# A change to a kernel

A Trainium2 kernel in raw Bass. Each change is traced through the code before it is run; then its result is given, and at the end why.

## The inputs

The reference program's inputs, by name, type and shape:

~~~text
L0_attn_x: float32 [4, 1024, 128]
L0_attn_c_attn_w: float32 [384, 128]
L0_attn_c_attn_b: float32 [384]
L0_attn_q2l_w: float32 [32, 8]
L0_attn_q2l_b: float32 [32]
L0_attn_kv2l_w: float32 [32, 8]
L0_attn_kv2l_b: float32 [32]
L0_attn_l2o_w: float32 [8, 32]
L0_attn_l2o_b: float32 [8]
L0_attn_wqk_w: float32 [32, 32]
L0_attn_wqk_b: float32 [32]
L0_attn_cproj_w: float32 [128, 128]
L0_attn_cproj_b: float32 [128]
L0_ffn_router_w: float32 [8, 128]
L0_ffn_w1: float32 [8, 128, 256]
L0_ffn_w2: float32 [8, 256, 128]
L0_c: float32 [4, 128]
L0_wmod: float32 [128, 768]
L1_attn_norm_w: float32 [128]
L1_attn_W1: float32 [128, 128]
L1_attn_W2: float32 [128, 128]
L1_attn_Wlast: float32 [128, 128]
L1_attn_conv_w: float32 [128, 3]
L1_attn_conv_b: float32 [128]
L1_attn_A: float32 [64]
L1_attn_Bw: float32 [64, 128]
L1_attn_Bb: float32 [64]
L1_attn_Cw: float32 [128, 64]
L1_attn_Cb: float32 [128]
L1_attn_Dw: float32 [128, 128]
L1_attn_Db: float32 [128]
L1_attn_dw: float32 [64, 128]
L1_attn_db: float32 [64]
L1_ffn_gate_weight: float32 [8, 128]
L1_ffn_W1: float32 [8, 128, 512]
L1_ffn_b1: float32 [8, 512]
L1_ffn_W2: float32 [8, 512, 128]
L1_ffn_b2: float32 [8, 128]
L1_ffn_Ws1: float32 [128, 512]
L1_ffn_bs1: float32 [512]
L1_ffn_Ws2: float32 [512, 128]
L1_ffn_bs2: float32 [128]
L1_c: float32 [4, 128]
L1_wmod: float32 [128, 768]
L2_attn_W_qkv: float32 [128, 3072]
L2_attn_W_out: float32 [1024, 128]
L2_ffn_W_fc: float32 [512, 128]
L2_ffn_W_proj: float32 [128, 512]
L2_c: float32 [4, 128]
L2_wmod: float32 [128, 768]
L3_attn_Wq: float32 [1024, 128]
L3_attn_Wk: float32 [256, 128]
L3_attn_Wv: float32 [256, 128]
L3_attn_Wo: float32 [128, 1024]
L3_ffn_weight: float32 [128, 128]
L3_ffn_aux_weight1: float32 [128, 128]
L3_ffn_aux_weight2: float32 [128, 128]
L3_ffn_bias: float32 [128]
L3_c: float32 [4, 128]
L3_wmod: float32 [128, 768]
~~~

## The kernel

This version passes the check below. Parts that the changes do not touch are left out, as marked.

~~~python
from contextlib import ExitStack
import numpy as np
import concourse.bass as bass
from concourse import mybir
F32, BF16, I32, U32, F32R = (mybir.dt.float32, mybir.dt.bfloat16, mybir.dt.int32, mybir.dt.uint32,
                             mybir.dt.float32r)
ALU, ACT, AX = mybir.AluOpType, mybir.ActivationFunctionType, mybir.AxisListType.X
ds = bass.ds
P = 128
B, T, C = 4, 1024, 128
NT = T // P
NTILES = B * NT
CHUNK = 512
NCH = T // CHUNK
LAYERS = 4
DEBUG = False
# ... lines 17 to 24 left out
class Ctx(dict):
    def __getattr__(self, name):
        return self[name]
def open_sb(nc, ctx, t, **shapes):
    for name, (shape, dt) in shapes.items():
        t[name] = ctx.enter_context(nc.sbuf_tensor(name, shape, dt))
def open_sems(nc, ctx, t, prefix, names):
    for n in names.split():
        t[n] = ctx.enter_context(nc.semaphore(prefix + n))
        t.finished.append(t[n])
# ... lines 35 to 38 left out
def await_loads(eng, t, names):
    for sem, count in {str(t.loads[n][0]): t.loads[n] for n in names.split()}.values():
        eng.wait_ge(sem, count)
APART = {}
def wait_apart(eng, sem, value):
# ... lines 44 to 55 stand in the diff
    ln_vector_scale(nc, dve, t, b)
def ln_vector_stats(nc, t, b):
    for j in range(NT):
        nc.vector.bn_stats(t.ln_st[:, j, :], t.x[:, ds(b * NT + j, 1), :]).then_inc(t.ln_stats, 1)
def ln_vector_aggregate(nc, dve, t, b):
    wait_apart(dve, t.ln_stats, b * NT + NT)
    for j in range(NT):
        nc.vector.bn_aggr(t.ln_mv[:, j, :], t.ln_st[:, j, :]).then_inc(t.ln_aggr, 1)
def ln_vector_scale(nc, dve, t, b):
    dve.wait_ge(t.ln_rstd, b + 1)
    for j in range(NT):
        nc.vector.tensor_scalar(t.xn[:, j, :], t.x[:, ds(b * NT + j, 1), :], t.ln_mv[:, j, 0:1],
                                t.ln_rs[:, j:j + 1], ALU.subtract, ALU.mult).then_inc(t.ln_xn, 1)
def ln_pool_rstd(nc, pool, t, b):
    wait_apart(pool, t.ln_aggr, b * NT + NT)
    nc.gpsimd.tensor_scalar(t.ln_ve[:, :], t.ln_mv[:, :, 1], LN_EPS, None, ALU.add).then_inc(t.ln_eps, 1)
    pool.wait_ge(t.ln_eps, b + 1)
    nc.gpsimd.tensor_tensor(t.ln_rs[:, :], t.ln_ve[:, :], t.minus_half[:, 0:NT], ALU.pow).then_inc(t.ln_rstd, 1)
# ... lines 74 to 77 left out
        mm = nc.tensor.transpose(t.ps_t[j // 4][:, (j % 4) * P:(j % 4 + 1) * P], t.xn[:, j, :], t.ident[:, :])
# ... lines 79 to 86 left out
def setup(nc, t, dram, weights):
    with ExitStack() as ctx:
        open_sb(nc, ctx, t, cT=([P, LAYERS * B], F32), sil=([P, LAYERS * B], F32),
                wmod=([P, LAYERS, 6 * C], F32), sil_rep=([P, LAYERS * B, P], F32),
                g_sign=([P, 2 * C], F32), g_abs=([P, 2 * C], F32))
        open_sems(nc, ctx, t, "setup_", "c_loaded wmod_loaded sil_done rep_done const_done id_zero id_done "
                  "mod_ps rows_ps mod_done sign_done abs_done rows_done")
        with nc.Block() as block:
            @block.sync
            def _(sp):
                sp.dma_start(t.cT[:, :], dram["cT"]).then_inc(t.c_loaded, 16)
                sp.dma_start(t.wmod[:, :, :], dram["wmod"].rearrange("l p n -> p l n")).then_inc(t.wmod_loaded, 16)
                sp.dma_start(t.x[:, :, :], dram["x"].rearrange("(n p) c -> p n c", p=P)).then_inc(t.x_loaded, 16)
                for name, dst, src in weights:
                    sp.dma_start(dst, src).then_inc(t.loads[name][0], 16)
                if DEBUG:
                    await_loads(sp, t, " ".join(name for name, _, _ in weights))
                    sp.wait_ge(t.x_loaded, 16)
# ... lines 105 to 116 left out
            def _(act):
                act.wait_ge(t.c_loaded, 16)
                nc.scalar.activation(t.sil[:, :], t.cT[:, :], ACT.Silu).then_inc(t.sil_done, 1)
# ... lines 120 to 140 left out
            def _(dve):
# ... lines 142 to 151 left out
                for n in range(LAYERS * B):
# ... lines 153 to 167 left out
                    dve.wait_ge(t.abs_done, n + 1)
# ... lines 169 to 175 stand in the diff
    UNITS_OF = [[unit for unit in UNIT_AT if n % shared == 0 or unit[0] == "q"] for n in range(B * groups)]
# ... lines 177 to 180 left out
    SLOTS = 4
# ... lines 182 to 187 left out
    NTC = len(turns)
# ... lines 189 to 195 stand in the diff
            "sc" + tag: ([P, SLOTS, H, T], F32), "pT" + tag: ([P, 2, NT * H, 2 * P], F32),
            "oT" + tag: ([P, groups * T], F32), "mask" + tag: ([P, CHUNK], F32),
            "low" + tag: ([P, SLOTS * H], F32), "low0" + tag: ([P, SLOTS * H], F32),
            "rsum" + tag: ([P, SLOTS * H], F32), "rinv" + tag: ([P, SLOTS * H], F32),
# ... lines 200 to 206 stand in the diff
        TURNED, VALUES, MISC = t.ps_t, t.ps_o[0], t.ps_o[1]
# ... lines 208 to 230 left out
        with nc.Block() as block:
            @block.sync
            def _(sp):
                sp.sem_inc(t.unit_done, 1)
# ... lines 235 to 240 stand in the diff
                pool.wait_ge(t.mask_zero, 1)
# ... lines 242 to 249 stand in the diff
                    n, kind, c = u
# ... lines 251 to 358 left out
            def _(dve):
# ... lines 360 to 399 left out
                def residual(b, i):
# ... lines 401 to 406 left out
                    dve.wait_ge(t.x_done, b * NT + (i + 1))
                def start():
                    dve.sem_inc(t.ev_done, EV0)
# ... lines 410 to 416 stand in the diff
                        unit(u, ps)
                    dve.wait_ge(t.mask_here, 1)
# ... lines 419 to 421 left out
                def group(n, g, side, first, last, next_b):
                    more = not last or next_b is not None
                    for s in range(NT):
# ... lines 425 to 438 left out
                        if next_b is not None and not last:
                            if s == 1:
                                ln_vector_stats(nc, t, next_b)
                            elif s == 2:
# ... lines 443 to 448 stand in the diff
                    take_output(n, groups - 1, PAIRS - 1)
# ... lines 450 to 505 left out
def compose_latent(nc, t):
    H = 4
    with ExitStack() as ctx:
        open_sb(nc, ctx, t, rep=([P, H + 1, P], F32))
        open_sems(nc, ctx, t, "lat_", "products_done rep_done bias_done rot_done sums_done const_ready")
        with nc.Block() as block:
# ... lines 512 to 541 left out
            def _(pe):
# ... lines 543 to 555 left out
                pe.wait_ge(t.loads["w_out0"][0], 1)
                nc.tensor.matmul(t.ps_o[1][:, 0:8], t.rot[:, :], t.lat_b[:, 0:8], start=True, stop=True)
                nc.tensor.matmul(t.ps_t[1][:, 0:C], t.rep[:, H, :], t.cprojT[:, :], start=True, stop=False)
# ... lines 559 to 565 stand in the diff
    UNITS_AT = {s: (2 * s - 4, 2 * s - 3) for s in range(2, NT)}
# ... lines 567 to 577 left out
    def split(s):
        tr = turns_of[s]
        cut = (len(tr) + 1) // 2
        return tr[:cut], UNITS_AT.get(s, ())[0:1], tr[cut:], UNITS_AT.get(s, ())[1:2]
    ring = []
    for s in range(NT):
        early, u0, late, u1 = split(s)
        ring += [("turn", c) for c in early] + [("unit", u) for u in u0] + [("turn", c) for c in late] + [("unit", u) for u in u1]
# ... lines 586 to 602 stand in the diff
        RING, VALUES = (t.ps_t[0], t.ps_t[1], t.ps_o[1]), t.ps_o[0]
# ... lines 604 to 636 left out
        with nc.Block() as block:
# ... lines 638 to 763 left out
            def _(dve):
# ... lines 765 to 800 left out
                def norm_ahead(b, c):
                    dve.wait_ge(t.ln_tr, b * NCH + (c + 1))
                    nc.vector.tensor_scalar(t.hT[:, c * CHUNK:(c + 1) * CHUNK], VALUES[:, :],
                                            t.modT[:, ds(b + CA * B, 1)], t.modT[:, ds(b + SA * B, 1)], ALU.mult, ALU.add)\
# ... lines 805 to 818 stand in the diff
                    dve.sem_inc(t.ev_done, EV0)
                    dve.sem_inc(t.pv_done, PV0)
                    dve.sem_inc(t.oR_done, OR0)
# ... lines 822 to 830 left out
                def group(n, g, side, first, last, next_b):
                    more = not last or next_b is not None
                    for s in range(NT):
# ... lines 834 to 851 left out
                        if next_b is not None and not last:
                            if s == 1:
                                ln_vector_stats(nc, t, next_b)
                            elif s == 2:
# ... lines 856 to 861 stand in the diff
# ... lines 862 to 923 left out
            def _(pool):
# ... lines 925 to 947 left out
                def group(n, g, side, first, last, next_b):
                    more = not last or next_b is not None
                    for s in range(NT):
# ... lines 951 to 954 left out
                        for u in UNITS_AT.get(s, ()) if more else ():
# ... lines 956 to 961 stand in the diff
def experts_tensor(nc, pe, t, b, w1, w2, hT, nf, units, extra=None, between=None, follows=False):
# ... lines 963 to 990 left out
def experts_scalar(nc, act, t, b, nf, units, func, bias, between=None, follows=False):
# ... lines 992 to 1001 left out
def experts_vector(nc, dve, t, b, units, weight, layer, ne, between=None):
# ... lines 1003 to 1024 left out
def ffn_residual(nc, dve, t, b, c, layer):
    k = b * NCH + (c + 1)
    nc.vector.tensor_tensor(t.acc[:, :, :], t.acc[:, :, :],
                            t.gate_rows[:, ds(b + layer * B, 1), C:2 * C].to_broadcast([P, 4, C]), ALU.mult)\
        .then_inc(t.gated_done, 1)
    dve.wait_ge(t.gated_done, k)
# ... lines 1031 to 1056 stand in the diff
                    pe.wait_ge(t.hT_ready, b * NCH + NCH)
# ... lines 1058 to 1061 left out
                def between(b):
                    def at(u):
                        if u == 4:
                            pe.wait_ge(t.lg_done, b)
                            ln_tensor_transpose(nc, pe, t, b)
                        elif u == 7:
                            route(b)
                    return at
# ... lines 1070 to 1078 left out
            def _(dve):
                def modulate(b):
                    ln_vector_modulate(nc, dve, t, b, 0, CB, SB,
                                       [t.f0_hT[:, b % 2, c * CHUNK:(c + 1) * CHUNK] for c in range(NCH)])
# ... lines 1083 to 1120 left out
                def between(b):
                    def at(u):
# ... lines 1123 to 1135 stand in the diff
                    act.wait_ge(t.step, b * STEP + 1)
                    nc.scalar.activation(t.eg[:, :], t.gap[:, :], ACT.Exp).then_inc(t.exp_done, 1)
                def between(b):
                    def at(u):
                        if u == 11:
                            gap_weight(b)
                    return at
                gap_weight(0)
                for b in range(B):
                    experts_scalar(nc, act, t, b, NF, units, ACT.Gelu, lambda e, f: 0.0,
# ... lines 1146 to 1157 stand in the diff
                s_w1=([P, 3, C], F32), s_w2=([P, C], F32), s_wl=([P, B, C], F32), s_negA=([P, 4], F32),
# ... lines 1159 to 1164 left out
        S, OO, TT = t.ps_s, t.ps_oo, t.ps_tt
        def half(a):
            return slice(a * H, (a + 1) * H)
        with nc.Block() as block:
            @block.scalar
            def _(act):
# ... lines 1171 to 1184 left out
                def normalise(b):
                    act.wait_ge(t.rr_done, b + 1)
                    if b:
# ... lines 1188 to 1194 stand in the diff
                        act.wait_ge(t.tr_done, 2 * b + c + 1)
# ... lines 1196 to 1251 left out
            def _(pool):
                await_loads(pool, t, "WlT")
                def deviation(b):
                    j = slice(b * NT, (b + 1) * NT)
                    pool.wait_ge(t.ln_aggr, (b + 1) * NT)
                    nc.gpsimd.tensor_scalar(t.s_ve[:, j], t.s_mv[:, j, 1], LN_EPS, None, ALU.add).then_inc(t.ln_eps, 1)
                    pool.wait_ge(t.ln_eps, b + 1)
                    nc.gpsimd.tensor_tensor(t.s_rs[:, j], t.s_ve[:, j], t.minus_half[:, 0:NT], ALU.pow).then_inc(t.ln_rstd, 1)
# ... lines 1260 to 1265 left out
                def modulate(b):
                    h = t.s_h[:, b * NT:(b + 1) * NT, :]
                    pool.wait_ge(t.ln_scaled, (b + 1) * NT)
                    nc.gpsimd.tensor_tensor(h, h, t.ca_rows[:, b:b + 1, :].to_broadcast([P, NT, C]), ALU.mult)\
                        .then_inc(t.scaled_p, 1)
                    pool.wait_ge(t.scaled_p, b - 1)
                    nc.gpsimd.tensor_tensor(h, h, t.sa_rows[:, b:b + 1, :].to_broadcast([P, NT, C]), ALU.add)\
                        .then_inc(t.h_p, 1)
                def carry(b):
# ... lines 1275 to 1277 left out
                    nc.gpsimd.tensor_tensor(h, h, t.gate_rows[:, b + B:b + B + 1, 0:C].to_broadcast([P, NT, C]), ALU.mult)\
# ... lines 1279 to 1285 stand in the diff
                root(0)
# ... lines 1287 to 1293 left out
                carry(1)
# ... lines 1295 to 1300 stand in the diff
                def columns(c):
                    return slice(c * CHUNK, (c + 1) * CHUNK)
                def turn(b):
                    if b == 2:
                        pe.wait_ge(t.bev_done, 1)
                    for j in range(NT):
                        if j % 4 == 0:
# ... lines 1308 to 1314 stand in the diff
                    if b:
# ... lines 1316 to 1389 left out
            def _(dve):
                await_loads(dve, t, "conv_rows norm_w Avec Cb Db W1T W2T")
                def statistics(b):
                    for r in range(b * NT, (b + 1) * NT):
                        nc.vector.bn_stats(t.s_st[:, r, :], t.x[:, r, :]).then_inc(t.ln_stats, 1)
                    dve.wait_ge(t.ln_stats, (b + 1) * NT)
                    for r in range(b * NT, (b + 1) * NT):
                        nc.vector.bn_aggr(t.s_mv[:, r, :], t.s_st[:, r, :]).then_inc(t.ln_aggr, 1)
                def scale(b):
                    dve.wait_ge(t.ln_rstd, b + 1)
                    for j in range(NT):
                        r = b * NT + j
                        nc.vector.tensor_scalar(t.s_h[:, r, :], t.x[:, r, :], t.s_mv[:, r, 0:1], t.s_rs[:, r:r + 1],
# ... lines 1403 to 1410 stand in the diff
                def negative_abs(p):
# ... lines 1412 to 1446 left out
                def residual(p):
                    for a in range(2):
                        b = 2 * p + a
                        x = t.x[:, b * NT:(b + 1) * NT, :]
                        dve.wait_ge(t.last_done, b + 1)
# ... lines 1452 to 1463 stand in the diff
                nc.vector.tensor_scalar(t.s_w2[:, :], t.W2T[:, :], t.norm_w[:, 0:1], None, ALU.mult).then_inc(t.w_done, 1)
                nc.vector.memset(t.s_xnT[:, :, 0:2], 0.0).then_inc(t.const_done, 1)
# ... lines 1466 to 1483 left out
                negative_abs(1)
# ... lines 1485 to 1494 stand in the diff
    NC = B * NCH
# ... lines 1496 to 1498 left out
    PIECES = 2 * NC * NF
# ... lines 1500 to 1505 stand in the diff
                cnt=([P, 2], F32), flag=([P, E8 * NTILES], F32), rank=([P, E8 * NTILES], F32),
# ... lines 1507 to 1511 left out
        with nc.Block("experts") as block:
# ... lines 1513 to 1626 left out
            def _(dve):
# ... lines 1628 to 1632 left out
                def modulate(b):
                    ln_vector_modulate(nc, dve, t, b, 1, CB, SB, [t.g_hT[:, b * T + c * CHUNK:b * T + (c + 1) * CHUNK]
                                                                  for c in range(NCH)])
                def scores(b):
# ... lines 1637 to 1643 stand in the diff
                        ln_vector_aggregate(nc, dve, t, b + 1)
# ... lines 1645 to 1715 left out
                for u, (c, e) in enumerate(units):
# ... lines 1717 to 1719 left out
                    for j in range(4):
                        k = 4 * c + j
                        if e > 1:
                            dve.wait_ge(t.acc_done, (u - 1) * 4 + (j + 1))
                        nc.vector.scalar_tensor_tensor(out=t.acc[:, j, :], in0=t.ps_y[u % 2][:, j * C:(j + 1) * C],
                                                       scalar=t.gate[:, k, e:e + 1], in1=t.acc[:, j, :],
# ... lines 1726 to 1731 stand in the diff
            def _(act):
# ... lines 1733 to 1750 left out
                experts_scalar(nc, act, t, 0, NF, units, ACT.Gelu_apprx_tanh,
# ... lines 1752 to 1770 stand in the diff
            @block.tensor
            def _(pe):
# ... lines 1773 to 1790 left out
                for b in range(B):
# ... lines 1792 to 1796 left out
                    for c in range(NCH):
# ... lines 1798 to 1803 stand in the diff
                    ln_scalar_modulate(nc, act, t, b, 2, CB, SB, [t.f2_hT[:, b % 2, c * CHUNK:(c + 1) * CHUNK] for c in range(NCH)])
# ... lines 1805 to 1812 stand in the diff
                            act.wait_ge(t.x_done, (b - 2) * NCH + (c + 1))
# ... lines 1814 to 1817 left out
            def _(dve):
# ... lines 1819 to 1840 left out
                def gate(b, c):
                    dve.wait_ge(t.fires, b * NCH * FIRES + (SEQ_STEPS - 1) * NCH + c + 1)
                    n = b + 2 * B
                    nc.vector.scalar_tensor_tensor(out=t.f2_s[:, c, :, :], in0=t.f2_s[:, c, :, :], scalar=1.0 / SEQ_STEPS,
                                                   in1=t.gate_rows[:, n:n + 1, C:2 * C].to_broadcast([P, 4, C]),
                                                   op0=ALU.mult, op1=ALU.mult).then_inc(t.gated_done, 1)
                def add(b, c):
# ... lines 1848 to 1860 stand in the diff
# ... lines 1861 to 1866 left out
# ... lines 1867 to 1887 stand in the diff
            def _(sp):
                for b in range(B):
                    sp.wait_ge(t.x_done, b * NCH + NCH)
                    sp.dma_start(out.rearrange("(b n p) c -> p b n c", p=P, n=NT)[:, ds(b, 1), :, :],
                                 t.x[:, ds(b * NT, NT), :].unsqueeze(1)).then_inc(t.stored, 16)
                sp.wait_ge(t.stored, 16 * B)
# ... lines 1894 to 1931 left out
            def _(dve):
# ... lines 1933 to 1938 left out
                def gate(b, c):
                    dve.wait_ge(t.tanh_done, b * NCH + (c + 1))
                    n = b + 3 * B
                    nc.vector.tensor_tensor(t.f3_o[:, c, :, :], t.f3_o[:, c, :, :],
                                            t.gate_rows[:, n:n + 1, C:2 * C].to_broadcast([P, 4, C]), ALU.mult).then_inc(t.gated_done, 1)
                def add(b, c):
# ... lines 1945 to 1951 stand in the diff
# ... lines 1952 to 1956 left out
                    for step in (gate, add):
                        for c in range(NCH):
# ... lines 1959 to 1965 stand in the diff
    ("gwT", [P, EXPERTS]), ("b1_cols", [P, 9 * 4]), ("b2_rows", [9, C]),
]
LATENT = [
    ("wqk_bd", [P, P]), ("wqk_b", [P, 1]), ("cos", [P, T]), ("sin", [P, T]),
]
FACTORS = [
# ... lines 1972 to 1975 left out
EXPERTS1 = [
    ("f1_w1", [P, 9, 512]), ("f1_w2", [P, 9, 4, C]),
    ("W1T", [P, C]), ("W2T", [P, C]), ("WlT", [P, C]), ("BwT", [P, 64]), ("CwT", [P, C]), ("DwT", [P, C]),
    ("dwT", [P, 64]), ("conv_rows", [P, 3 * C]), ("conv_b", [P, 1]), ("norm_w", [P, 1]), ("Avec", [P, 1]), ("Bb", [P, 1]),
    ("Cb", [P, 1]), ("Db", [P, 1]), ("db", [P, 1]),
]
# ... lines 1982 to 1986 left out
def open_weights(nc, ctx, t, dram, label, group):
    loads = []
    landed = ctx.enter_context(nc.semaphore(label + "_loaded"))
    t.finished.append(landed)
    for name, shape in group:
        open_sb(nc, ctx, t, **{name: (shape, F32)})
        t.loads[name] = (landed, 16 * len(group))
        dst = t[name]
        src = dram[name]
        if name in ROW_VECTORS:
# ... lines 1997 to 2023 stand in the diff
            loads += open_weights(nc, early, t, dram, "experts0", EXPERTS0)
            with ExitStack() as latent:
# ... lines 2026 to 2030 left out
                with ExitStack() as composing:
                    loads = open_weights(nc, composing, t, dram, "factors", FACTORS) + loads
# ... lines 2033 to 2063 stand in the diff
                def _(sp):
                    await_loads(sp, t, " ".join(name for name, _, _ in loads))
                    sp.dma_start(out.rearrange("(n p) c -> p n c", p=P), t.x[:, :, :]).then_inc(t.x_out, 16)
                    sp.wait_ge(t.x_out, 16)
# ... lines 2068 to 2138 left out
    dram = {k: nc.dram_tensor("in_" + k, list(v.shape), F32, kind="ExternalInput").ap() for k, v in arrays.items()}
# ... lines 2140 to 2149 left out
~~~

## The check

Each version is built for the chip and then run in the instruction-level simulator with its race detector on. The run must end, and the outputs must be finite and agree with the reference within bounds. A version can fail by a data race, a semaphore race, a deadlock, NaN or inf, wrong values, a read of memory that it has not written, or a refusal by the build. The simulator fills memory that was never written with NaN and refuses most reads of bytes that still belong to an earlier tile.

## Change 1, to the kernel above

~~~diff
--- before.py
+++ after.py
@@ -44,12 +44,19 @@
     eng.wait_ge(sem, value)
     eng.sem_inc(APART["sem"], 1)
 LN_SEMS = "ln_stats ln_aggr ln_eps ln_rstd ln_xn ln_tr hT_ready"
-def open_ln(nc, ctx, t, tag):
-    open_sb(nc, ctx, t, **{
-        "ln_st" + tag: ([P, NT, 6], F32), "ln_mv" + tag: ([P, NT, 2], F32), "ln_ve" + tag: ([P, NT], F32),
-        "ln_rs" + tag: ([P, NT], F32), "xn" + tag: ([P, NT, C], F32)})
-    for n in ("ln_st", "ln_mv", "ln_ve", "ln_rs", "xn"):
-        t[n] = t[n + tag]
+LN_TILES = "ln_st ln_mv ln_ve ln_rs xn"
+def open_norm(nc, ctx, t, prefix):
+    ahead = Ctx({n: t[n] for n in ("x", "minus_half", "finished") + tuple(LN_TILES.split())})
+    open_sems(nc, ctx, ahead, prefix, LN_SEMS)
+    return ahead
+def used_up(t, loads, stages, norm):
+    needed = [t.loads[n][0] for n in loads.split()] + [norm[s][n] for s in stages.split() for n in LN_SEMS.split()] + [t.x_out]
+    used = [sem for sem in t.finished if all(sem is not other for other in needed)]
+    t.finished[:] = needed
+    return used
+def adopt_norm(t, norm):
+    for n in LN_SEMS.split():
+        t[n] = norm[n]
 def ln_vector_normalise(nc, dve, t, b):
     ln_vector_stats(nc, t, b)
     ln_vector_aggregate(nc, dve, t, b)
@@ -169,7 +176,7 @@
                     nc.vector.scalar_tensor_tensor(out=t.gate_rows[:, n, :], in0=t.g_abs[:, :], scalar=0.25,
                                                    in1=t.g_sign[:, :], op0=ALU.max, op1=ALU.mult)\
                         .then_inc(t.rows_done, 1)
-def paired_attention(nc, t, layer, groups, w_dram, shared):
+def paired_attention(nc, t, layer, groups, w_dram, shared, norm, ahead, loads):
     H, D = 2, 64
     PAIRS = NT // 2
     UNIT_AT = {("k", 0): 2, ("q", 0): 3, ("v", 0): 4, ("k", 1): 5, ("q", 1): 6, ("v", 1): 7}
@@ -189,7 +196,7 @@
     def at(n, i):
         return (n, i) if i < NT else (n + 1, i - NT)
     with ExitStack() as ctx:
-        open_ln(nc, ctx, t, tag)
+        adopt_norm(t, norm)
         open_sb(nc, ctx, t, **{
             "hT" + tag: ([P, T], F32), "wbuf" + tag: ([P, 3 * C], F32),
             "qT" + tag: ([P, 2, T], F32), "kT" + tag: ([P, 2, T], F32), "vv" + tag: ([P, 2, NT, C], F32),
@@ -200,7 +207,7 @@
             "att_out" + tag: ([P, C], F32), "table_in" + tag: ([P, 1], F32)})
         for n in "hT wbuf qT kT vv sc pT oT mask low low0 rsum rinv att_out table_in".split():
             t[n] = t[n + tag]
-        open_sems(nc, ctx, t, f"att{layer}_", LN_SEMS + " w_here unit_done kq_read v_read table_here mask_zero mask_here "
+        open_sems(nc, ctx, t, f"att{layer}_", "w_here unit_done kq_read v_read table_here mask_zero mask_here "
                   "qk_done ev_done exp_done tr_done copied pv_done rinv_done norm_done o_done "
                   "out_done scaled_done x_done")
         SCORES = [[t.ps_s[slot][:, h * CHUNK:(h + 1) * CHUNK] for h in range(H)] for slot in range(2)]
@@ -235,6 +242,9 @@
                 for n in range(B * groups):
                     sp.wait_ge(t.unit_done, (MADE[last_unit(n - 1)] if n else 0) + 1)
                     sp.dma_start(t.wbuf[:, :], w_dram[n % groups, :, :]).then_inc(t.w_here, 16)
+                    if n == 0:
+                        for name, dst, src in loads:
+                            sp.dma_start(dst, src).then_inc(t.loads[name][0], 16)
             @block.gpsimd
             def _(pool):
                 nc.gpsimd.memset(t.mask[:, :], 0.0).then_inc(t.mask_zero, 1)
@@ -242,8 +252,9 @@
                 nc.gpsimd.affine_select(out=t.mask[:, CHUNK - P:CHUNK], in_=t.mask[:, CHUNK - P:CHUNK],
                                         compare_op=ALU.is_ge, fill=MASKED, base=0, pattern=[[-1, P]],
                                         channel_multiplier=1).then_inc(t.mask_here, 1)
-                with pool.Fori(0, B) as b:
+                for b in range(1, B):
                     ln_pool_rstd(nc, pool, t, b)
+                ln_pool_rstd(nc, pool, ahead, 0)
             @block.tensor
             def _(pe):
                 def unit(u, ps):
@@ -410,7 +421,6 @@
                     dve.sem_inc(t.o_done, O0)
                     dve.sem_inc(t.pv_done, PV0)
                     dve.sem_inc(t.scaled_done, SC0)
-                    ln_vector_normalise(nc, dve, t, 0)
                     ln_vector_modulate(nc, dve, t, 0, layer, CA, SA,
                                        [t.hT[:, c * CHUNK:(c + 1) * CHUNK] for c in range(NCH)])
                     for u, ps in first_units():
@@ -443,6 +453,13 @@
                                 ln_vector_aggregate(nc, dve, t, next_b)
                             elif s == 4:
                                 ln_vector_scale(nc, dve, t, next_b)
+                        elif n == B * groups - 2:
+                            if s == 1:
+                                ln_vector_stats(nc, ahead, 0)
+                            elif s == 2:
+                                ln_vector_aggregate(nc, dve, ahead, 0)
+                            elif s == 4:
+                                ln_vector_scale(nc, dve, ahead, 0)
                 def finish(b, next_b):
                     n = b * groups + (groups - 1)
                     take_output(n, groups - 1, PAIRS - 2)
@@ -559,7 +576,7 @@
                 for g in range(H):
                     mm = nc.tensor.matmul(t.ps_t[1][:, 0:C], t.rep[:, g, :], t.w_out[0][:, g, :], start=False, stop=(g == H - 1))
                 mm.then_inc(t.sums_done, 1)
-def latent_attention(nc, t):
+def latent_attention(nc, t, norm, ahead):
     H, D, G = 4, LATENT_DIM, 4
     UNITS = [(kind, c) for c in range(NCH) for kind in ("q", "rq", "k", "rk", "w", "v")]
     NU = len(UNITS)
@@ -586,17 +603,17 @@
     place = {entry: k for k, entry in enumerate(ring)}
     assert len(ring) % 3 == 0
     with ExitStack() as ctx:
-        open_ln(nc, ctx, t, tag)
+        adopt_norm(t, norm)
         open_sb(nc, ctx, t, **{
             "hT" + tag: ([P, T], F32), "qT" + tag: ([P, 2, T], F32), "kT" + tag: ([P, 2, T], F32),
             "vv" + tag: ([P, 2, NT, C], F32), "sc" + tag: ([P, H, ROOM * P], F32), "pT" + tag: ([P, NT * H, P], F32),
             "oT" + tag: ([P, G * T], F32), "mask" + tag: ([P, CHUNK], F32), "rope" + tag: ([P, 4, CHUNK], F32),
             "low" + tag: ([P, 4 * H], F32), "low0" + tag: ([P, 4 * H], F32),
-            "rsum" + tag: ([P, 4 * H], F32), "rinv" + tag: ([P, 2 * H], F32), "oR" + tag: ([P, 2, 2 * P], F32),
+            "rsum" + tag: ([P, 4 * H], F32), "rinv" + tag: ([P, 2 * H], F32), "oR" + tag: ([P, 2, 2 * P], F32), "att_out" + tag: ([P, C], F32),
             "table_in" + tag: ([P, 1], F32)})
-        for n in "hT qT kT vv sc pT oT mask rope low low0 rsum rinv oR table_in".split():
+        for n in "hT qT kT vv sc pT oT mask rope low low0 rsum rinv oR att_out table_in".split():
             t[n] = t[n + tag]
-        open_sems(nc, ctx, t, "att0_", LN_SEMS + " unit_done rope_read side_read rope_q rope_k table_here mask_zero mask_here "
+        open_sems(nc, ctx, t, "att0_", "unit_done rope_read side_read rope_q rope_k table_here mask_zero mask_here "
                   "qk_done ev_done exp_done tr_done copied pv_done rinv_done spread_done oR_done o_done "
                   "out_done biased_done scaled_done x_done")
         SCORES = [t.ps_s[h // 2][:, (h % 2) * CHUNK:(h % 2 + 1) * CHUNK] for h in range(H)]
@@ -805,14 +822,14 @@
                         .then_inc(t.hT_ready, 1)
                 def residual(b, i):
                     dve.wait_ge(t.out_done, b * NT + (i + 1))
-                    nc.vector.tensor_tensor(t.xn[:, 0, :], t.ps_o[i % 2][:, 0:C], t.out_b_rows[:, :], ALU.add)\
+                    nc.vector.tensor_tensor(t.att_out[:, :], t.ps_o[i % 2][:, 0:C], t.out_b_rows[:, :], ALU.add)\
                         .then_inc(t.biased_done, 1)
                     dve.wait_ge(t.biased_done, b * NT + (i + 1))
-                    nc.vector.tensor_tensor(t.xn[:, 0, :], t.xn[:, 0, :], t.gate_rows[:, ds(b, 1), 0:C], ALU.mult)\
+                    nc.vector.tensor_tensor(t.att_out[:, :], t.att_out[:, :], t.gate_rows[:, ds(b, 1), 0:C], ALU.mult)\
                         .then_inc(t.scaled_done, 1)
                     dve.wait_ge(t.scaled_done, b * NT + (i + 1 + SC0))
                     nc.vector.tensor_tensor(t.x[:, ds(b * NT + i, 1), :], t.x[:, ds(b * NT + i, 1), :],
-                                            t.xn[:, 0, :].unsqueeze(1), ALU.add).then_inc(t.x_done, 1)
+                                            t.att_out[:, :].unsqueeze(1), ALU.add).then_inc(t.x_done, 1)
                     dve.wait_ge(t.x_done, b * NT + (i + 1))
                 def start():
                     dve.wait_ge(t.x_loaded, 16)
@@ -856,6 +873,13 @@
                                 ln_vector_aggregate(nc, dve, t, next_b)
                             elif s == 4:
                                 ln_vector_scale(nc, dve, t, next_b)
+                        elif n == B * G - 2:
+                            if s == 1:
+                                ln_vector_stats(nc, ahead, 0)
+                            elif s == 2:
+                                ln_vector_aggregate(nc, dve, ahead, 0)
+                            elif s == 4:
+                                ln_vector_scale(nc, dve, ahead, 0)
                 def finish(b, next_b):
                     n = b * G + (G - 1)
                     row_scale(n, NT - 1)
@@ -956,6 +980,8 @@
                             unit(n + 1, u, 1 - side)
                         if next_b is not None and not last and s == 2:
                             ln_pool_rstd(nc, pool, t, next_b)
+                        elif n == B * G - 2 and s == 2:
+                            ln_pool_rstd(nc, pool, ahead, 0)
                 def finish(b, next_b):
                     normalise(b * G + (G - 1), G - 1, NT - 1)
                 over_batches(start, group, finish, pool)
@@ -1031,26 +1057,30 @@
     xs = t.x[:, ds(b * NT + 4 * c, 4), :]
     nc.vector.tensor_tensor(xs, xs, t.acc[:, :, :], ALU.add).then_inc(t.x_done, 1)
     dve.wait_ge(t.x_done, k)
-FFN_SEMS = LN_SEMS + " h_done act_done y_done acc_done gated_done x_done"
+FFN_SEMS = "h_done act_done y_done acc_done gated_done x_done"
 def open_ffn(nc, ctx, t, layer, nf):
     tag = f"_F{layer}"
-    open_ln(nc, ctx, t, tag)
     open_sb(nc, ctx, t, **{"hid" + tag: ([P, 2, nf, CHUNK], F32), "acc" + tag: ([P, 4, C], F32)})
     t["hid"], t["acc"] = t["hid" + tag], t["acc" + tag]
     t["ps_h"] = [t.ps_s[i // 2][:, (i % 2) * CHUNK:(i % 2 + 1) * CHUNK] for i in range(4)]
     t["ps_y"] = t.ps_o
-def moe_top2(nc, t):
+def moe_top2(nc, t, norm, ahead, loads, used):
     F, NF = 256, 2
     units = [(c, e) for c in range(NCH) for e in range(EXPERTS)]
     E8 = EXPERTS
     STEP = 8
     with ExitStack() as ctx:
         open_ffn(nc, ctx, t, 0, NF)
+        adopt_norm(t, norm)
         open_sb(nc, ctx, t, f0_hT=([P, 2, T], F32), lg=([P, NT, E8], F32), top=([P, NT, E8], F32),
                 topi=([P, NT, E8], U32), topf=([P, NT, 2], F32), gap=([P, NT], F32), eg=([P, NT], F32),
                 den=([P, NT], F32), pw=([P, NT, 2], F32), hot=([P, 2, NT, E8], F32), gw=([P, 2, NT, E8], F32))
         open_sems(nc, ctx, t, "moe0_", FFN_SEMS + " lg_ps lg_done top_done idx_done step exp_done gw_done")
         with nc.Block() as block:
+            @block.sync
+            def _(sp):
+                for name, dst, src in loads:
+                    sp.dma_start(dst, src).then_inc(t.loads[name][0], 16)
             @block.tensor
             def _(pe):
                 def route(b):
@@ -1123,13 +1153,21 @@
                         if u in pieces:
                             pieces[u](b)
                     return at
+                def scan_norm(u):
+                    if u == 0:
+                        ln_vector_stats(nc, ahead, 0)
+                    elif u == 1:
+                        ln_vector_aggregate(nc, dve, ahead, 0)
+                    elif u == 3:
+                        ln_vector_scale(nc, dve, ahead, 0)
                 await_loads(dve, t, "iota8")
                 for u in sorted(pieces):
-                    pieces[u](0)
+                    if u >= 5:
+                        pieces[u](0)
                 for b in range(B):
                     dve.wait_ge(t.step, b * STEP + STEP)
                     experts_vector(nc, dve, t, b, units, lambda b, c, j, e: t.gw[:, b % 2, 4 * c + j, e:e + 1], 0, E8,
-                                   between=between(b + 1) if b + 1 < B else None)
+                                   between=between(b + 1) if b + 1 < B else scan_norm)
             @block.scalar
             def _(act):
                 def gap_weight(b):
@@ -1146,12 +1184,15 @@
                                    between=between(b + 1) if b + 1 < B else None, follows=b > 0)
             @block.gpsimd
             def _(pool):
-                for b in range(B):
+                for b in range(1, B):
                     ln_pool_rstd(nc, pool, t, b)
-def gated_scan(nc, t):
+                for sem in used:
+                    pool.sem_clear(sem)
+                ln_pool_rstd(nc, pool, ahead, 0)
+def gated_scan(nc, t, norm, ahead):
     H, PAIRS = 64, B // 2
     with ExitStack() as ctx:
-        open_sb(nc, ctx, t, s_h=([P, B * NT, C], F32), s_xn=([P, NT, C], F32), s_xnT=([P, 2, 2 + T], F32),
+        open_sb(nc, ctx, t, s_h=([P, B * NT, C], F32), s_xnT=([P, 2, 2 + T], F32),
                 s_xc=([P, B, T], F32), s_sz=([P, B, T], F32), s_v=([P, PAIRS, T], F32), s_a=([P, PAIRS, T], F32),
                 s_dl=([P, PAIRS, T], F32), s_bv=([P, PAIRS, T], F32), s_cum=([P, PAIRS, 1 + T], F32),
                 s_ones=([P, T], F32), s_ms=([P, B * NT], F32), s_me=([P, B * NT], F32), s_rr=([P, B * NT], F32),
@@ -1188,7 +1229,7 @@
                         act.wait_ge(t.tr_done, 2 * b)
                     for j in range(NT):
                         r = b * NT + j
-                        nc.scalar.activation(t.s_xn[:, j, :], t.s_h[:, r, :], ACT.Copy, scale=t.s_rr[:, r:r + 1])\
+                        nc.scalar.activation(t.xn[:, j, :], t.s_h[:, r, :], ACT.Copy, scale=t.s_rr[:, r:r + 1])\
                             .then_inc(t.sxn_done, 1)
                 def take_turned(b):
                     for c in range(NCH):
@@ -1279,7 +1320,8 @@
                         .then_inc(t.tmp_done, 1)
                     pool.wait_ge(t.tmp_done, b + 1)
                     nc.gpsimd.tensor_tensor(x, x, h, ALU.add).then_inc(t.res_done, 1)
-                deviation(0)
+                pool.sem_inc(t.ln_eps, 1)
+                pool.sem_inc(t.ln_rstd, 1)
                 deviation(1)
                 for b in range(B):
                     nc.gpsimd.tensor_tensor(t.s_wl[:, b, :], t.WlT[:, :], t.gate_rows[:, b + B, 0:C], ALU.mult).then_inc(t.wl_done, 1)
@@ -1295,6 +1337,7 @@
                 root(3)
                 carry(2)
                 carry(3)
+                ln_pool_rstd(nc, pool, ahead, 0)
             @block.tensor
             def _(pe):
                 await_loads(pe, t, "BwT CwT DwT dwT")
@@ -1308,7 +1351,7 @@
                             pe.wait_ge(t.sxn_done, b * NT + j + 4)
                             if b:
                                 pe.wait_ge(t.tev_done, 2 * (b - 1) + j // 4 + 1)
-                        mm = nc.tensor.transpose(t.ps_t[j // 4][:, (j % 4) * P:(j % 4 + 1) * P], t.s_xn[:, j, :], t.ident[:, :])
+                        mm = nc.tensor.transpose(t.ps_t[j // 4][:, (j % 4) * P:(j % 4 + 1) * P], t.xn[:, j, :], t.ident[:, :])
                         if j % 4 == 3:
                             mm.then_inc(t.tr_done, 1)
                 def convolve(b):
@@ -1403,8 +1446,9 @@
                                                 ALU.subtract, ALU.mult).then_inc(t.ln_scaled, 1)
                 def modulate(b):
                     h = t.s_h[:, b * NT:(b + 1) * NT, :]
-                    dve.wait_ge(t.ln_scaled, (b + 1) * NT)
-                    nc.vector.tensor_tensor(h, h, t.ca_rows[:, b:b + 1, :].to_broadcast([P, NT, C]), ALU.mult)\
+                    if b:
+                        dve.wait_ge(t.ln_scaled, (b + 1) * NT)
+                    nc.vector.tensor_tensor(h, h if b else t.xn[:, :, :], t.ca_rows[:, b:b + 1, :].to_broadcast([P, NT, C]), ALU.mult)\
                         .then_inc(t.scaled_v, 1)
                     dve.wait_ge(t.scaled_v, b + 1)
                     nc.vector.tensor_tensor(h, h, t.sa_rows[:, b:b + 1, :].to_broadcast([P, NT, C]), ALU.add).then_inc(t.h_v, 1)
@@ -1452,12 +1496,14 @@
                         dve.wait_ge(t.res_done, b + 1)
                         nc.vector.tensor_tensor(x, (OO, TT)[a][:, :].rearrange("p (j c) -> p j c", c=C), x, ALU.add)\
                             .then_inc(t.x_done, 1)
-                statistics(0)
+                dve.sem_inc(t.ln_stats, NT)
+                dve.sem_inc(t.ln_aggr, NT)
+                dve.sem_inc(t.ln_scaled, NT)
+                dve.wait_ge(norm.ln_xn, NT)
+                modulate(0)
                 nc.vector.scalar_tensor_tensor(out=t.s_negA[:, 0:1], in0=t.Avec[:, :], scalar=-1.0, in1=t.Avec[:, :],
                                                op0=ALU.mult, op1=ALU.min).then_inc(t.a0, 1)
                 statistics(1)
-                scale(0)
-                modulate(0)
                 nc.vector.scalar_tensor_tensor(out=t.s_w1[:, :, :], in0=t.W1T[:, :].unsqueeze(1).to_broadcast([P, 3, C]),
                                                scalar=t.norm_w[:, 0:1], in1=t.conv_rows[:, :].rearrange("p (k c) -> p k c", c=C),
                                                op0=ALU.mult, op1=ALU.mult).then_inc(t.w_done, 1)
@@ -1485,10 +1531,15 @@
                 gated(0)
                 decay(1)
                 residual(0)
+                dve.wait_ge(t.x_done, 1)
+                ln_vector_stats(nc, ahead, 0)
+                ln_vector_aggregate(nc, dve, ahead, 0)
                 state(1)
+                dve.wait_ge(t.tr_done, 2 * B)
+                ln_vector_scale(nc, dve, ahead, 0)
                 gated(1)
                 residual(1)
-def moe_global(nc, t):
+def moe_global(nc, t, norm, ahead, used):
     F, NF = 512, 4
     NE = EXPERTS + 1
     E8 = EXPERTS
@@ -1500,6 +1551,7 @@
     NORM_PIECES, SOFTMAX_PIECES, TAIL_PIECES = 19, 5, 6
     with ExitStack() as ctx:
         open_ffn(nc, ctx, t, 1, NF)
+        adopt_norm(t, norm)
         open_sb(nc, ctx, t, g_hT=([P, B * T], F32), sc=([P, NTILES, E8], F32), sc_mx=([P, NTILES], F32),
                 sc_sum=([P, NTILES], F32), sc_e=([P, E8, NTILES], F32), gate=([P, NTILES, NE], F32),
                 gateT=([NE, B * T], F32), thr=([P, 1], I32), cand=([P, 1], I32), inc=([P, 1], I32),
@@ -1637,7 +1689,6 @@
                     dve.wait_ge(t.lg_ps, b + 1)
                     nc.vector.tensor_copy(t.sc[:, b * NT:(b + 1) * NT, :],
                                           LOGITS[:, 0:NT * E8].rearrange("p (j e) -> p j e", e=E8)).then_inc(t.lg_done, 1)
-                ln_vector_normalise(nc, dve, t, 0)
                 for b in range(B):
                     if b + 1 < B:
                         ln_vector_stats(nc, t, b + 1)
@@ -1726,6 +1777,12 @@
                                                        op0=ALU.mult, op1=ALU.add).then_inc(t.acc_done, 1)
                     if e == E8 - 1 and c + 1 < NC:
                         keep_turned(c + 1)
+                    if c == NC - 1 and e == 2:
+                        ln_vector_stats(nc, ahead, 0)
+                    elif c == NC - 1 and e == 3:
+                        ln_vector_aggregate(nc, dve, ahead, 0)
+                    elif c == NC - 1 and e == 5:
+                        ln_vector_scale(nc, dve, ahead, 0)
                     if e == E8:
                         residual(c)
             @block.scalar
@@ -1752,19 +1809,23 @@
                                lambda e, f: t.b1_cols[:, e * NF + f:e * NF + f + 1])
             @block.gpsimd
             def _(pool):
-                for b in range(B):
+                for b in range(1, B):
                     ln_pool_rstd(nc, pool, t, b)
+                for sem in used:
+                    pool.sem_clear(sem)
+                ln_pool_rstd(nc, pool, ahead, 0)
 def ln_scalar_modulate(nc, act, t, b, layer, scale, shift, hT):
     for c in range(NCH):
         act.wait_ge(t.ln_tr, b * NCH + (c + 1))
         nc.scalar.activation(hT[c], t.ps_t[c][:, :], ACT.Identity, bias=t.modT[:, b + (layer * 6 + shift) * B:b + (layer * 6 + shift) * B + 1],
                              scale=t.modT[:, b + (layer * 6 + scale) * B:b + (layer * 6 + scale) * B + 1]).then_inc(t.hT_ready, 1)
-def spiking_mlp(nc, t):
+def spiking_mlp(nc, t, norm, ahead):
     NF = 4
     U = NCH * NF
     with ExitStack() as ctx:
         open_ffn(nc, ctx, t, 2, NF)
-        open_sb(nc, ctx, t, f2_hT=([P, 2, T], F32), f2_r=([P, NCH, NF, CHUNK], F32), f2_y=([P, 2, NCH, 4, C], F32),
+        adopt_norm(t, norm)
+        open_sb(nc, ctx, t, f2_hT=([P, 2, T], F32), f2_y=([P, 2, NCH, 4, C], F32),
                 f2_n=([P, 2, NCH, 4, C], F32), f2_t=([P, NCH, 4, C], F32), f2_s=([P, NCH, 4, C], F32))
         open_sems(nc, ctx, t, "mlp2_", FFN_SEMS + " sq_done taken drift fires")
         with nc.Block() as block:
@@ -1798,6 +1859,10 @@
                         project(b, c)
             @block.scalar
             def _(act):
+                def square(b, i):
+                    act.wait_ge(t.act_done, b * U + i + 1)
+                    r = t.hid[:, i // NF, i % NF, :]
+                    nc.scalar.activation(r, r, ACT.Square).then_inc(t.sq_done, 1)
                 for b in range(B):
                     if b >= 2:
                         act.wait_ge(t.h_done, (b - 1) * U)
@@ -1805,8 +1870,11 @@
                     for i in range(U):
                         act.wait_ge(t.h_done, b * U + i + 1)
                         if b:
-                            act.wait_ge(t.sq_done, (b - 1) * U + i + 1)
-                        nc.scalar.activation(t.f2_r[:, i // NF, i % NF, :], t.ps_h[i % 4], ACT.Relu).then_inc(t.act_done, 1)
+                            act.wait_ge(t.y_done, (b - 1) * NCH + i // NF + 1)
+                        nc.scalar.activation(t.hid[:, i // NF, i % NF, :], t.ps_h[i % 4], ACT.Relu).then_inc(t.act_done, 1)
+                        if i:
+                            square(b, i - 1)
+                    square(b, U - 1)
                     for c in range(NCH):
                         act.wait_ge(t.y_done, b * NCH + (c + 1))
                         if b >= 2:
@@ -1848,13 +1916,12 @@
                     dve.wait_ge(t.gated_done, b * NCH + (c + 1))
                     xs = t.x[:, b * NT + 4 * c:b * NT + 4 * c + 4, :]
                     nc.vector.tensor_tensor(xs, xs, t.f2_s[:, c, :, :], ALU.add).then_inc(t.x_done, 1)
-                ln_vector_normalise(nc, dve, t, 0)
                 for b in range(B):
-                    if b + 1 < B:
-                        ln_vector_stats(nc, t, b + 1)
-                        ln_vector_aggregate(nc, dve, t, b + 1)
-                        dve.wait_ge(t.ln_tr, b * NCH + NCH)
-                        ln_vector_scale(nc, dve, t, b + 1)
+                    coming, k = (t, b + 1) if b + 1 < B else (ahead, 0)
+                    ln_vector_stats(nc, coming, k)
+                    ln_vector_aggregate(nc, dve, coming, k)
+                    dve.wait_ge(t.ln_tr, b * NCH + NCH)
+                    ln_vector_scale(nc, dve, coming, k)
                     for c in range(NCH):
                         first(b, c)
                     for s in range(1, SEQ_STEPS):
@@ -1867,21 +1934,14 @@
                 dve.wait_ge(t.x_done, B * NCH)
             @block.gpsimd
             def _(pool):
-                ln_pool_rstd(nc, pool, t, 0)
-                for b in range(B):
-                    if b + 1 < B:
-                        ln_pool_rstd(nc, pool, t, b + 1)
-                    for i in range(U):
-                        pool.wait_ge(t.act_done, b * U + i + 1)
-                        if b:
-                            pool.wait_ge(t.y_done, (b - 1) * NCH + i // NF + 1)
-                        r = t.f2_r[:, i // NF, i % NF, :]
-                        nc.gpsimd.tensor_tensor(t.hid[:, i // NF, i % NF, :], r, r, ALU.mult).then_inc(t.sq_done, 1)
-def linear_chain(nc, t, out):
+                for b in range(1, B):
+                    ln_pool_rstd(nc, pool, t, b)
+                ln_pool_rstd(nc, pool, ahead, 0)
+def linear_chain(nc, t, out, norm):
     with ExitStack() as ctx:
-        open_ln(nc, ctx, t, "_F3")
+        adopt_norm(t, norm)
         open_sb(nc, ctx, t, f3_hT=([P, 2, T], F32), f3_o=([P, NCH, 4, C], F32), f3_m=([P, 4, C], F32))
-        open_sems(nc, ctx, t, "chain3_", LN_SEMS + " weight_ps weight_sb y_done biased tanh_done gated_done x_done stored")
+        open_sems(nc, ctx, t, "chain3_", "weight_ps weight_sb y_done biased tanh_done gated_done x_done stored")
         t["ps_y"] = t.ps_o
         with nc.Block() as block:
             @block.sync
@@ -1945,7 +2005,6 @@
                     dve.wait_ge(t.gated_done, b * NCH + (c + 1))
                     xs = t.x[:, b * NT + 4 * c:b * NT + 4 * c + 4, :]
                     nc.vector.tensor_tensor(xs, xs, t.f3_o[:, c, :, :], ALU.add).then_inc(t.x_done, 1)
-                ln_vector_normalise(nc, dve, t, 0)
                 for b in range(B):
                     if b + 1 < B:
                         ln_vector_stats(nc, t, b + 1)
@@ -1959,7 +2018,7 @@
                             step(b, c)
             @block.gpsimd
             def _(pool):
-                for b in range(B):
+                for b in range(1, B):
                     ln_pool_rstd(nc, pool, t, b)
 ALWAYS = [
     ("router", [P, EXPERTS]), ("iota8", [P, EXPERTS]),
@@ -1997,27 +2056,23 @@
             src = src.to_broadcast([P, shape[1]])
         loads.append((name, dst[tuple(slice(None) for _ in shape)], src))
     return loads
-def load_weights(nc, t, label, loads):
-    with nc.Block(label + "_weights") as block:
-        @block.sync
-        def _(sp):
-            for name, dst, src in loads:
-                sp.dma_start(dst, src).then_inc(t.loads[name][0], 16)
-            if DEBUG:
-                await_loads(sp, t, loads[0][0])
 def build(nc, dram, out, last=99, first=0):
     t = Ctx()
     t["finished"] = []
     with ExitStack() as ctx:
         APART["sem"] = ctx.enter_context(nc.semaphore("waits_apart"))
         open_sb(nc, ctx, t, x=([P, NTILES, C], F32), ident=([P, P], F32),
-                tri=([P, P], F32), ones=([P, P], F32), minus_half=([P, NT], F32), modT=([P, LAYERS * 6 * B], F32),
+                tri=([P, P], F32), ones=([P, P], F32), minus_half=([P, NT], F32),
+                ln_st=([P, NT, 6], F32), ln_mv=([P, NT, 2], F32), ln_ve=([P, NT], F32), ln_rs=([P, NT], F32),
+                xn=([P, NT, C], F32), modT=([P, LAYERS * 6 * B], F32),
                 gate_rows=([P, LAYERS * B, 2 * C], F32), sa_rows=([P, B, C], F32), ca_rows=([P, B, C], F32))
         t["ps_s"] = [ctx.enter_context(nc.psum_tensor(f"ps_s{i}", [P, 2 * CHUNK], F32)) for i in range(2)]
         t["ps_tt"], t["ps_oo"] = (ctx.enter_context(nc.psum_tensor(n, [P, 2 * CHUNK], F32)) for n in ("ps_t", "ps_o"))
         t["ps_t"] = [t.ps_tt[:, i * CHUNK:(i + 1) * CHUNK] for i in range(2)]
         t["ps_o"] = [t.ps_oo[:, i * CHUNK:(i + 1) * CHUNK] for i in range(2)]
         open_sems(nc, ctx, t, "", "x_loaded x_out")
+        norm = {stage: open_norm(nc, ctx, t, stage + "_") for stage in
+                ("att0", "moe0", "scan0", "moe1", "att2")}
         t["w_out"], t["loads"] = {}, {}
         loads = open_weights(nc, ctx, t, dram, "always", ALWAYS)
         with ExitStack() as early:
@@ -2033,31 +2088,27 @@
                     setup(nc, t, dram, loads)
                     compose_latent(nc, t)
                 if first < 1 <= last:
-                    latent_attention(nc, t)
-            load_weights(nc, t, "experts1", open_weights(nc, early, t, dram, "experts1", EXPERTS1))
+                    latent_attention(nc, t, norm["att0"], norm["moe0"])
+            loads = open_weights(nc, early, t, dram, "experts1", EXPERTS1)
             if first < 2 <= last:
-                moe_top2(nc, t)
+                moe_top2(nc, t, norm["moe0"], norm["scan0"], loads,
+                         used_up(t, "gwT f1_w1 f0_w1", "moe0 scan0 moe1 att2", norm))
             if first < 3 <= last:
-                gated_scan(nc, t)
+                gated_scan(nc, t, norm["scan0"], norm["moe1"])
             if first < 4 <= last:
-                moe_global(nc, t)
-        with nc.Block("recycle") as block:
-            @block.gpsimd
-            def _(pool):
-                for sem in t.finished:
-                    pool.sem_clear(sem)
+                moe_global(nc, t, norm["moe1"], norm["att2"], used_up(t, "gwT f1_w1", "moe1 att2", norm))
+        norm.update({stage: open_norm(nc, ctx, t, stage + "_") for stage in ("mlp2", "att3", "chain3")})
         loads = open_weights(nc, ctx, t, dram, "late", LATE)
-        load_weights(nc, t, "late", loads)
         for layer in (2, 3):
             t.w_out[layer] = t[f"w_out{layer}"]
         if first < 5 <= last:
-            paired_attention(nc, t, 2, 8, dram["wqkv2"], 1)
+            paired_attention(nc, t, 2, 8, dram["wqkv2"], 1, norm["att2"], norm["mlp2"], loads)
         if first < 6 <= last:
-            spiking_mlp(nc, t)
+            spiking_mlp(nc, t, norm["mlp2"], norm["att3"])
         if first < 7 <= last:
-            paired_attention(nc, t, 3, 8, dram["wqkv3"], 2)
+            paired_attention(nc, t, 3, 8, dram["wqkv3"], 2, norm["att3"], norm["chain3"], [])
         if first < 8 <= last:
-            linear_chain(nc, t, out)
+            linear_chain(nc, t, out, norm["chain3"])
         else:
             with nc.Block() as block:
                 @block.sync
~~~

### Trace

1. Hunks in order.
- `open_ln` is replaced by `open_norm`, `used_up` and `adopt_norm`. `ln_st`, `ln_mv`, `ln_ve`, `ln_rs`, `xn` become single global tiles, and each stage gets seven LN semaphores.
- `paired_attention`: batch 0's norm moves to the previous stage, SP issues the late loads, the pool loop starts at 1, and `ahead` work runs at `n == B * groups - 2`.
- `latent_attention`: `att_out` replaces `xn[:, 0, :]` as residual scratch; `ahead` work on DVE and Pool.
- `moe_top2`: SP issues the experts1 loads; `scan_norm`; Pool clears `used`.
- `gated_scan`: `s_xn` becomes `xn`; batch 0 comes from `xn`; four counters are bumped by hand; `ahead` for moe1.
- `moe_global`: batch 0's norm removed, `ahead` at the last chunk, clears.
- `spiking_mlp`: `f2_r` removed, squares move from Pool to ACT in place in `hid`; `ahead` at b = 3.
- `linear_chain`, `build`: first norm removed; both load blocks and the recycle block removed.

2. Names. `ahead` is a `Ctx` with `x`, `minus_half`, `finished`, the five tiles and the seven semaphores. The stats helper uses `ln_st, x, ln_stats`; aggregate adds `ln_mv, ln_aggr`; scale uses `xn, ln_rs, ln_rstd, ln_xn`; Pool uses `ln_ve, ln_eps, minus_half`. All exist, and the tiles are opened before `norm = {...}`. `finished` is the same list object, and `t.finished[:] = needed` changes it in place.

3. Counts across a boundary. For moe0, latent's DVE at n = 14 (B*G-2 = 16-2) leaves `ln_stats` = `ln_aggr` = `ln_xn` = 8, and Pool at s = 2 leaves `ln_eps` = `ln_rstd` = 1. `moe_top2`'s Pool begins at b = 1 with `wait_apart(pool, t.ln_aggr, 16)` and `ln_eps` >= 2. These fit, as does b = 3 with 32 and 4. Latent keeps its own batch-0 norm in `start()`, since no earlier stage takes it on as `ahead` work.

4. Does latent overwrite `xn` while it is needed? Batch 3's transposes were waited for by `norm_ahead` (`dve.wait_ge(t.ln_tr, ...)`) before group 14. Later residuals would have destroyed row block 0 of `xn`, but they now write `t.att_out`. That closes it. Batch 0 of `x` had its residuals waited for with `x_done`. The helper `over_batches` is left out, so the type of `n` in `n == B * G - 2` inside a possible run-time loop is not visible.

5. `ln_rs` and `ln_mv` are shared now. Pool writes `ln_rs` for the next norm only after that norm's eight `bn_aggr` increments. Those follow the previous scale on DVE, whose queue is strict FIFO by the Trainium skill's PSUM page. The overwrite of `ln_mv` follows a scale that itself waited for `ln_rstd`, so Pool's read was over.

6. `moe_top2`. Pieces with u < 5 are skipped for batch 0, and `scan_norm` at u = 0, 1, 3 mirrors a stats, aggregate, scale spacing; the table itself is left out. At b = 3 the transposes of batch 3 were consumed by DVE's modulate during b = 2, so `xn` is free. `x` batch 0 was finished at b = 0 under `dve.wait_ge(t.x_done, k)`.

7. Do the clears hit a live semaphore? `used_up` is evaluated as an argument, before `moe_top2` opens its own semaphores. It keeps gwT's (ALWAYS, which also serves iota8), f1_w1's (EXPERTS1), f0_w1's, `x_out`, and moe0, scan0, moe1, att2. Cleared are setup, compose and latent semaphores, `x_loaded`, and att0's norm; their blocks are over. The second call keeps moe1 and att2 and clears moe0's, the scan's and the f0_w1 semaphore. `APART["sem"]` never joins `finished`. The stages after moe1 draw on numbers cleared by those two lists; how the builder hands out freed numbers is not shown.

8. `gated_scan`, batch 0. DVE does `wait_ge(norm.ln_xn, NT)`, then `modulate(0)` reads `xn` ([P, 8, 128]) into `s_h`. The bumps give `ln_stats` = `ln_aggr` = `ln_scaled` = 8 and Pool's `ln_eps` = `ln_rstd` = 1. `statistics(1)` then reaches 16, `deviation(1)` waits for 16 and for `ln_eps` >= 2, and `scale(1)` waits for `ln_rstd` >= 2. Each of these has one producing engine. Batch 0 of `s_mv` and `s_rs` is unwritten, but the printed readers use per-batch slices from 1 on.

9. Can ACT's `normalise(0)` overwrite `xn` under `modulate(0)`? It waits for `rr_done` >= 1 and reads `s_h`, which is modulate's result. The steps from `h_v` to `rr_done` are partly left out, but the reciprocal root of batch 0 is computed from `s_h`. For b >= 1 it waits `tr_done` 2b.

10. Scan's `ahead`. `wait_ge(t.x_done, 1)` means batch 0's residual; both increments of `residual(0)` come from DVE in order. The scale waits `tr_done` >= 8, so PE has read the last `xn`, and PE had waited on ACT's writes through `sxn_done`. Is there a cycle? DVE then waits for `ahead.ln_rstd`, which Pool reaches after `carry(3)`. `carry` produces `res_done`, which `residual` consumes, so carry precedes `residual(1)` and need not wait for it. Its first wait is left out; nothing printed makes it depend on `gated(1)`. `state(1)` lies before the wait. No cycle is visible.

11. `moe_global`. `ahead` runs at c = 7, e = 2, 3, 5. Chunks 0 and 1 of `x` (batch 0) were finished at c = 0, 1. The norm transposes ended in the first phase, each consumed by modulate. Pool finishes b = 1..3, clears, then serves `ahead`.

12. `spiking_mlp`. ACT does relu 0, relu 1, square 0, ..., relu 7, square 6, square 7. Square i waits `act_done` >= 8b+i+1, a real wait for its own result. `sq_done` still gains 8 per batch. Relu for b waits `y_done` >= 2(b-1)+i//4+1, so PE has read `hid`. `hid` is [P, 2, 4, 512], which suits i // 4 and i % 4.

13. Suspicion: square 3 is issued after relu 4, which needs `h_done` of unit 4. Does PE hold unit 4 behind `project(b, 0)`? The PE block shows `for c in range(NCH):` followed directly by `project(b, c)`, with other lines of the b loop before it. The projections thus form their own loop, which points to all eight hidden units being issued first. Unit 4's bank `ps_h[0]` needs only relu 0's `act_done`. The cycle does not arise in that order.

14. Its `ahead` at b = 3: `wait_ge(t.ln_tr, 8)` covers the last transposes before `xn` is rewritten. `x` batch 0 was added in an earlier iteration, followed by DVE waits on later DVE results such as `gated_done` for batches 1 and 2, so the read is ordered.

15. Loads. Both removed blocks only issued DMAs; their wait was under `DEBUG`. Consumers already used `await_loads`. The new issues come after the previous stage's block, and `open_weights` still runs before the issue. No operand moves to an illegal memory: Pool touches SBUF only, and ACT's Square works SBUF to SBUF.

16. Space. The scan grows by 4416-4096 = 320 bytes, latent by 512, and the mlp shrinks by 16 KiB. Setup grows by 4416, beside far smaller buffers than latent's; the totals cannot be formed.

17. No fault found. The riskiest new access is the scan's rewrite of `xn` for moe1, closed by `dve.wait_ge(t.tr_done, 2 * B)`. What remains open is left-out code: `carry`'s wait, `over_batches`, and PE's order in the mlp. A pass is forecast, with a deadlock as the likeliest alternative.

Verdict before the run: it passes the check (chance of passing: 75 in 100).

### Result

The version passed the check. It also gave the right result on a Trainium2 chip.

## Why change 1 passed

A near version failed with a data race:

~~~text
RaceCondition: Single-core race (core 0)
READ(x) without proper synchronization with prior op WRITE(x) which is DVE instruction #2606, but this READ is only synchronized with DVE instructions through #2603.
Prior Instruction I-17191 : DVE TensorTensor wait:S[scan_res_done]>=1 out=[dt.float32@x_set:[[4096, 128], [1, 1024]]] in=[dt.float32@ps_o_set:[[1024, 128], [1, 1024]], dt.float32@x_set:[[4096, 128], [1, 1024]]] op=AluOpType.add  update:S[scan_x_done]++1
Current Instruction I-17195 : DVE BNStats out=[dt.float32@ln_st_set:[[48, 128], [1, 6]]] in=[dt.float32@x_set:[[4096, 128], [1, 128]]]  update:S[moe1_ln_stats]++1
~~~

From that version to this one:

~~~diff
--- before.py
+++ after.py
@@ -1532,4 +1532,5 @@
                 decay(1)
                 residual(0)
+                dve.wait_ge(t.x_done, 1)
                 ln_vector_stats(nc, ahead, 0)
                 ln_vector_aggregate(nc, dve, ahead, 0)
~~~

The easiest place to break was `gated_scan`'s DVE block, which now takes moe1's first statistics inside the scan. `residual(0)` adds into `x` for batches 0 and 1, each add ending in `.then_inc(t.x_done, 1)`; `ln_vector_stats(nc, ahead, 0)` then reads batch 0 of `x` on the same engine. `dve.wait_ge(t.x_done, 1)` holds the read until the first add has completed. The count fits: batch 0's add is the first increment, and DVE alone makes them.

The near version lacks only that line. Its message names I-17191, the add that waits `scan_res_done` >= 1 (`b + 1` with b = 0), writing `x`, and I-17195, the `BNStats` that updates `moe1_ln_stats`. The read was synchronised with DVE only through #2603, short of write #2606.

The deciding rule stands in the message and in the Trainium skill's VectorE page: program order does not make a same-engine read-after-write safe; a semaphore does. That page also says one intervening DVE op removes the stale read, and batch 1's add stands between, so the near version's harm on a chip is not run. Before the change moe1's first statistics ran in `moe_global`'s own block, after the scan's block.

The trace in hindsight. The forecast was right. Step 10 decided it: it read `wait_ge(t.x_done, 1)` as batch 0's residual, but gave no reason why one engine must wait on itself. Step 17 ranked the `xn` rewrite and `dve.wait_ge(t.tr_done, 2 * B)` as riskiest; the run shows only that the `x` read breaks without its wait.

One count in step 1 is false: `gated_scan` bumps five counters by hand (`ln_stats`, `ln_aggr`, `ln_scaled`, `ln_eps`, `ln_rstd`), not four; step 8 lists all five, so the verdict did not rest on it. The other numbers agree on a recount: 4416, 320, 512 and 16384 bytes; `tr_done` 8; group 14; waits of 16 and 32.

Step 5 leans on queue order, which alone is not completion; here Pool also waits for the `bn_aggr` increments, which come behind the previous scale on DVE. Steps 4, 10, 11 and 13 rest partly on left-out lines (`over_batches`, `carry`, `residual(c)`, the PE block). The pass settles for this build the doubts on space, recycled semaphores, `carry`'s wait and the ACT/PE cycle.

To carry over. When a stage's first statistics move into the tail of the previous stage on the same VectorE queue, check that a semaphore wait covers the last write of the rows they read, and count which increment belongs to those rows.
